# A change to a kernel

A Trainium2 kernel in raw Bass. Each change is traced through the code before it is run; then its result is given, and at the end why.

## The inputs

The reference program's inputs, by name, type and shape:

~~~text
x: float32 [2, 512, 128]
ctx_1024: float32 [2, 32, 128]
mask_BxS2_bf1: bool [2, 32]
g_xattn: float32 [1]
g_ffn: float32 [1]
L0_xattn_ln_x_g: float32 [128]
L0_xattn_ln_x_b: float32 [128]
L0_xattn_ln_l_g: float32 [128]
L0_xattn_ln_l_b: float32 [128]
L0_xattn_qn_g: float32 [64]
L0_xattn_kn_g: float32 [64]
L0_xattn_Wq: float32 [128, 1024]
L0_xattn_Wkv: float32 [128, 2048]
L0_xattn_Wout: float32 [1024, 128]
L0_xattn_bout: float32 [128]
L0_ffn_kernel_router_DE: float32 [128, 8]
L0_ffn_kernel_gating_EDF: float32 [8, 128, 256]
L0_ffn_kernel_up_EDF: float32 [8, 128, 256]
L0_ffn_kernel_down_EFD: float32 [8, 256, 128]
~~~

## The kernel

This version passes the check below. Parts that the changes do not touch are left out, as marked.

~~~python
from contextlib import ExitStack
import concourse.bass as bass
from concourse import mybir
P = 128
F32 = mybir.dt.float32
F32R = mybir.dt.float32r
F16 = mybir.dt.float16
BF16 = mybir.dt.bfloat16
U8 = mybir.dt.uint8
ALU = mybir.AluOpType
ACT = mybir.ActivationFunctionType
AX_X = mybir.AxisListType.X
LN_EPS = 1e-5
RMS_EPS = 1e-8
V_SCALE = 32.0
MASKED = 1e30
def flamingo_gated_block(nc, x, ctx_in, mask, g_xattn, g_ffn, ln_x_g, ln_x_b, ln_l_g, ln_l_b, qn_g, kn_g,
                         Wq, Wkv, Wout, bout, router, w_gate, w_up, w_down, out):
    B, N, D = x.shape
    C = ctx_in.shape[1]
    DH = qn_g.shape[0]
    INNER = Wq.shape[1]
    H = INNER // DH
    HG = 4
    NG = H // HG
    GC = HG * DH
    QT = N // P
    T = B * QT
    UNITS = B * NG
    SLOTS = 8 * UNITS
    E, _, F = w_gate.shape
    FC = F // P
    W3 = 3 * GC
    BC = B * C
    VW = 2 * DH + 1
    M_ROWS = DH + HG
    with ExitStack() as ctx:
        def sb(name, shape, dt):
            return ctx.enter_context(nc.sbuf_tensor(name, shape, dt))
        def ps(name, shape, dt):
            return ctx.enter_context(nc.psum_tensor(name, shape, dt))
        def sem(name):
            return ctx.enter_context(nc.semaphore(name))
# ... lines 44 to 47 left out
        tv = ps("tv", [P, 512], F32)
        o_ps = [ps(f"o_ps{k}", [P, 512], F32) for k in range(2)]
# ... lines 50 to 70 left out
        gu_hi = [sb(f"gu_hi{k}", [P, E * F], F16) for k in range(2)]
        wd_hi = sb("wd_hi", [P, E * FC * D], F16)
        stats = sb("stats", [P, T + 1, 6], F32)
        moments = sb("moments", [P, T + 1, 2], F32)
# ... lines 75 to 80 left out
        LNW = B * N + P
        lnT_hi = sb("lnT_hi", [P, LNW], F16)
        lnT_lo = sb("lnT_lo", [P, LNW], F16)
        squares = sb("squares", [P, 2, 512], F32)
        sumsq = sb("sumsq", [P, QT, 8], F32)
        meansq = sb("meansq", [P, QT, 8], F32)
        rms_r = sb("rms_r", [P, QT, 8], F32)
        qk = [sb(f"qk{k}", [P, 512], F32) for k in range(2)]
        HL = [sb(f"hl{k}", [P, 2, 4, N], F16) for k in range(2)]
        W1 = [sb(f"w1_{k}", [P, 4, 2, N], F16) for k in range(2)]
        W2 = [sb(f"w2_{k}", [P, 4, 2, N], F16) for k in range(2)]
        v_flat = [sb(f"v{k}", [P, QT * 2 * HG * VW], F16) for k in range(2)]
        V = [v[:, :].rearrange("p (t h c) -> p t h c", t=QT, c=VW) for v in v_flat]
        kc_sq = sb("kc_sq", [BC, 16], F32)
        kc_ms = sb("kc_ms", [BC, 16], F32)
        kc_r = sb("kc_r", [BC, 16], F32)
        kc_hl = sb("kc_hl", [P, 2, H // 2, BC], F16)
        vc = sb("vc", [BC, H, VW], F16)
        K1c = [sb(f"k1c{k}", [P, 640], F16) for k in range(2)]
        K2c = [sb(f"k2c{k}", [P, 640], F16) for k in range(2)]
        Vbd = [sb(f"vbd{k}", [P, HG, VW], F16) for k in range(2)]
        nm_main = sb("nm_main", [P, 2, HG, QT], F32)
        nm_ctx = sb("nm_ctx", [P, 2, HG, QT], F32)
        nm16 = sb("nm16", [P, QT, HG], F16)
        nmT = sb("nmT", [HG, QT, P], F16)
        NP = 4
        p = [sb(f"p{k}", [P, 1024], F32) for k in range(NP)]
        p_hi = [p[k][:, :].bitcast(BF16).rearrange("p (n two) -> p n two", two=2)[:, :, 1] for k in range(NP)]
        p_lo = [sb(f"p_lo{k}", [P, 1024], F16) for k in range(NP)]
        pc = [sb(f"pc{k}", [P, 512], F32) for k in range(2)]
        pc_hi = [pc[k][:, :].bitcast(BF16).rearrange("p (n two) -> p n two", two=2)[:, :, 1] for k in range(2)]
        pc_lo = [sb(f"pc_lo{k}", [P, 512], F16) for k in range(2)]
        inv = sb("inv", [P, 2, QT], F32)
        o_sb = [sb(f"o_sb{k}", [P, QT, INNER], F32) for k in range(B)]
# ... lines 115 to 117 left out
        x2T = lnT
        x2T_hi, x2T_lo = (sb(f"x2T_{n}", [P, B * N], F16) for n in ("hi", "lo"))
        sqc, kcn = p[2], p[3]
        copies = [p_lo[k][:, :].bitcast(F32) for k in range(NP)]
# ... lines 122 to 130 left out
        NH = 3
# ... lines 132 to 140 left out
        whi_ok, wlo_ok = sem("whi_ok"), sem("wlo_ok")
        bn_ok, var_ok, lnr_ok, newton = sem("bn_ok"), sem("var_ok"), sem("lnr_ok"), sem("newton")
        z_ok, zT_ok, lnT_ok, lnhi_ok, lnlo_ok = (sem(n) for n in ("z_ok", "zT_ok", "lnT_ok", "lnhi_ok", "lnlo_ok"))
        qk_mm, sq_ok, ss_ok, ms_ok, rr_ok, norm_ok = (sem(n) for n in (
            "qk_mm", "sq_ok", "ss_ok", "ms_ok", "rr_ok", "norm_ok"))
        qkT_ok, hi_ok, lo_ok, v_mm, vhi_ok, vlo_ok = (sem(n) for n in (
            "qkT_ok", "hi_ok", "lo_ok", "v_mm", "vhi_ok", "vlo_ok"))
        ln1_step, z1_ok, ln1hi_ok, ln1lo_ok = (sem(n) for n in ("ln1_step", "z1_ok", "ln1hi_ok", "ln1lo_ok"))
        f32_ok, lop_ok, vf32_ok, vlop_ok = (sem(n) for n in ("f32_ok", "lop_ok", "vf32_ok", "vlop_ok"))
        w1_ok, w2_ok, sh_ok = ([sem(f"{n}{k}") for k in range(2)] for n in ("w1_ok", "w2_ok", "sh_ok"))
        kc_ok, vbd_ok = ([sem(f"{n}{k}") for k in range(2)] for n in ("kc_ok", "vbd_ok"))
        ck_mm, cv_mm, csq_ok, css_ok, cms_ok, crr_ok, cnorm_ok, ckT_ok, ckhi_ok, cklo_ok, cvhi_ok, cvlo_ok = (
            sem(n) for n in ("ck_mm", "cv_mm", "csq_ok", "css_ok", "cms_ok", "crr_ok", "cnorm_ok", "ckT_ok", "ckhi_ok",
                             "cklo_ok", "cvhi_ok", "cvlo_ok"))
        s_ok, mx_ok, cs_ok, cmx_ok, nm_ok, nmT_ok, nmc_ok = (sem(n) for n in (
            "s_ok", "mx_ok", "cs_ok", "cmx_ok", "nm_ok", "nmT_ok", "nmc_ok"))
        st_ok, exp_ok, plo_ok, pv_ok = (sem(n) for n in ("st_ok", "exp_ok", "plo_ok", "pv_ok"))
        cst_ok, cexp_ok, cplo_ok = (sem(n) for n in ("cst_ok", "cexp_ok", "cplo_ok"))
        inv_ok, o_ok = sem("inv_ok"), sem("o_ok")
        oT_mm, oTa_ok, y_mm, x1_ok = (sem(n) for n in ("oT_mm", "oTa_ok", "y_mm", "x1_ok"))
        gate_ok, z2b_ok = sem("gate_ok"), sem("z2b_ok")
        z2_ok, z2T_ok, x2T_ok, x2hi_ok, x2lo_ok, logit_ok = (sem(n) for n in (
            "z2_ok", "z2T_ok", "x2T_ok", "x2hi_ok", "x2lo_ok", "logit_ok"))
        rt_step, rt_exp_in, rt_exp, w_ok = sem("rt_step"), sem("rt_exp_in"), sem("rt_exp"), sem("w_ok")
        wsp_hi, wsp_lo, g_mm, u_mm, th_ok, gt_ok, hid_ok, hhi_ok, hlo_ok, d_mm, y_ok = (sem(n) for n in (
            "wsp_hi", "wsp_lo", "g_mm", "u_mm", "th_ok", "gt_ok", "hid_ok", "hhi_ok", "hlo_ok", "d_mm", "y_ok"))
        out_ok = sem("out_ok")
        def need(eng, s, count):
            if count > 0:
                eng.wait_ge(s, count)
        FIRST, LAST = -4, SLOTS + 4
        def batch(u):
            return u // NG
        def group(u):
            return u % NG
        qk_at = {8 * u - 20 + 2 * t: QT * u + t for u in range(2, UNITS) for t in range(QT)}
        t_at = {8 * u - 18 + 2 * t: QT * u + t for u in range(2, UNITS) for t in range(QT)}
        v_at = {16 * w - 13 + 4 * t: QT * w + t for w in range(1, UNITS // 2) for t in range(QT)}
        W_AT = {8 * u - 8 if u else FIRST: u for u in range(UNITS)}
        KC_AT = {8 * u - 7 if u else FIRST: u for u in range(UNITS)}
        VBD_AT = {8 * u - 4 if u else -1: u for u in range(UNITS)}
# ... lines 182 to 185 left out
        def s_pair(n):
            j = n + 11
            return j if 8 <= j < SLOTS else None
        def need_lo(eng, k):
            need(eng, lo_ok, min(k, QT) + max(k - 2 * QT, 0))
            need(eng, lop_ok, min(k, 2 * QT) - QT)
        def need_vlo(eng, k):
            need(eng, vlop_ok, min(k, QT))
            need(eng, vlo_ok, k - QT)
        def need_tv(eng, n):
            need(eng, vf32_ok, QT)
            need(eng, lo_ok, QT + len([m for m in t_at if m < n]))
            need(eng, vlo_ok, len([m for m in v_at if m < n]))
        W_PARTS = ([(0, 0, 2 * GC)] + [(g, GC, GC) for g in range(1, NG)] + [(1, 0, GC)]
                   + [(g, 2 * GC, GC) for g in range(NG)] + [(g, 0, GC) for g in range(2, NG)])
        W_ALL = len(W_PARTS)
        def is_slot(n):
            return 0 <= n < SLOTS
        def head_done(n):
            m = n - 3
            return m // 2 if is_slot(m) and m % 2 == 1 and n - 1 == m + 2 else None
        def qk_bank(tau):
            return big[:, 512 * (tau % QT):512 * (tau % QT + 1)] if tau < 2 * QT else pj[:, :]
        def turn_bank(tau):
            return (o_ps[tau % 2] if tau < 2 * QT else tv)[:, :]
        def first_v_bank(t):
            return (pj, tv)[t % 2][:, :]
        def ctx_banks():
            return tv, pj
        def o_part(G, q):
            return o_ps[G % 2][:, (DH + 1) * q:(DH + 1) * (q + 1)]
        OUT_AT = {49 + 2 * t: t for t in range(QT)}
        NORM_AT = 59
        O_ORDER = list(range(2 * QT)) + [2 * QT + 2 * t + h for h in range(2) for t in range(QT)]
        TURN_AT = {49 + i: i for i in range(3 * QT)}
        ROUTE_AT = {64: 0, 65: 1}
        HALF = INNER // 2
        def turned_o():
            return tv[:, 0:HALF]
        def o_half(j):
            return o_sb[j // (2 * QT)][:, j // 2 % QT, j % 2 * HALF:(j % 2 + 1) * HALF]
        def y_bank(t):
            return pj[:, t % QT * D:(t % QT + 1) * D]
        def logits(b):
            return tv[:, 0:QT * E]
        PART = 512
        PARTS = [(k, c) for k in (0, 2, 1) for c in range(E * F // PART)]
        SPLIT_AT = {49 + i: i for i in range(len(PARTS))}
        def expert_part(i):
            k, c = PARTS[i]
            cols = slice(c * PART, (c + 1) * PART)
            w, hi, lo = ((wg, gu_hi[0], gu_lo[0]), (wu, gu_hi[1], gu_lo[1]), (wd, wd_hi, wd_lo))[k]
            return w[:, cols], hi[:, cols], lo[:, cols]
        CH_B0A, CH_CTX, CH_B0B, CH_B1A, CH_2A, CH_2B, CH_B1B = range(7)
        CHAIN_ROWS = [P, BC, P, P, P, P]
        CHAIN_COLS = [QT, 1, QT, QT, QT, QT]
        XSLOTS = E * B * FC
        def is_xslot(n):
            return 0 <= n < XSLOTS
        def expert_of(n):
            return n // FC % E, n // (E * FC), n % FC
        TURN_X = {2 + t: 3 * QT + t for t in range(QT)}
        RES_X = {4 + t: QT + t for t in range(QT)}
        Z_X, ROWS_X, LOGIT_X = 8, 9, 11
# ... lines 250 to 252 left out
        def _(sp):
# ... lines 254 to 268 left out
            for h in range(HG):
                sp.dma_start(mask_cu[C * h:C * (h + 1), :], mask.rearrange("b c -> c b"),
                             allow_slow_non_contiguous=True).then_inc(mask_in, 16)
            sp.dma_start(bout_b[:, :], bout.partition_broadcast(P)).then_inc(rest_in, 16)
            sp.dma_start(wr[:, :], router).then_inc(rest_in, 16)
            sp.dma_start(wout[:, :, :], Wout.rearrange("(c p) d -> p c d", p=P)).then_inc(rest_in, 16)
            def slot(n):
                if n in W_AT:
                    u = W_AT[n]
                    need(sp, st_ok, 8 * (u - 1))
                    need(sp, cst_ok, u - 1)
                    sp.wait_ge(hi_ok, QT * (u + 1))
                    w1, w2, hl = W1[u % 2], W2[u % 2], HL[u % 2]
                    for odd in range(2):
                        rows = slice(DH * odd, DH * (odd + 1))
                        sp.dma_start(w1[0:DH, :, odd, :], hl[rows, 0, :, :]).then_inc(w1_ok[u % 2], 16)
                        sp.dma_start(w1[DH:P, 0:2, odd, :], hl[rows, 0, 0:2, :]).then_inc(w1_ok[u % 2], 16)
                    need_lo(sp, QT * (u + 1))
                    for odd in range(2):
                        rows = slice(DH * odd, DH * (odd + 1))
                        sp.dma_start(w1[DH:P, 2:4, odd, :], hl[rows, 1, 2:4, :]).then_inc(w1_ok[u % 2], 16)
                    for odd in range(2):
                        rows = slice(DH * odd, DH * (odd + 1))
                        sp.dma_start(w2[0:DH, 0:2, odd, :], hl[rows, 1, 0:2, :]).then_inc(w2_ok[u % 2], 16)
                        sp.dma_start(w2[0:DH, 2:4, odd, :], hl[rows, 0, 2:4, :]).then_inc(w2_ok[u % 2], 16)
                if n in KC_AT:
                    u = KC_AT[n]
# ... lines 296 to 325 left out
                if n == 46:
                    sp.wait_ge(w2_ok[0], 64 * (UNITS // 2))
                    sp.wait_ge(w1_ok[0], 96 * (UNITS // 2))
                    sp.wait_ge(s_ok, 8 * (UNITS - 1))
                    sp.dma_start(wg.rearrange("p (e f) -> p e f", e=E), w_gate.rearrange("e d f -> d e f")).then_inc(wg_in, 16)
# ... lines 331 to 334 left out
                if n == 54:
                    sp.wait_ge(w2_ok[1], 64 * (UNITS // 2))
                    sp.wait_ge(w1_ok[1], 96 * (UNITS // 2))
                    sp.wait_ge(s_ok, 8 * UNITS)
                    sp.dma_start(wu.rearrange("p (e f) -> p e f", e=E), w_up.rearrange("e d f -> d e f")).then_inc(wu_in, 16)
# ... lines 340 to 347 left out
        def _(pool):
# ... lines 349 to 358 left out
            def rsqrt(c):
                r, n = CHAIN_ROWS[c], CHAIN_COLS[c]
                pool.wait_ge(var_ok, c + 1)
                nc.gpsimd.tensor_tensor(ln_r[0:r, c, 0:n], ln_v[0:r, c, 0:n], power[0:r, 0:n], ALU.pow).then_inc(lnr_ok, 1)
            def weights_lo(i):
                g, first, width = W_PARTS[i]
                pool.wait_ge(whi_ok, g + 1)
                cols = slice(g * W3 + first, g * W3 + first + width)
                nc.gpsimd.tensor_tensor(wqkv_lo[:, cols], wqkv[:, cols], wqkv_hi[:, cols], ALU.subtract).then_inc(wlo_ok, 1)
            def inverse_rms(tau):
                pool.wait_ge(ms_ok, tau + 1)
                need(pool, norm_ok, tau - QT + 1)
                nc.gpsimd.tensor_tensor(rms_r[:, tau % QT, :], meansq[:, tau % QT, :], power[:, 0:8],
                                        ALU.pow).then_inc(rr_ok, 1)
            one = ident[0:HG, 0:HG]
            def one_hot(k):
                pool.wait_ge(const_z, 7 if k else 3)
                pool.wait_ge(ident_h_ok, 1)
                if k:
                    pool.wait_ge(rr_ok, 2 * QT + 2)
                nc.gpsimd.tensor_copy(W2[k][DH:M_ROWS, 2:4, :, :].rearrange("p a e n -> p (a e) n"),
                                      one.unsqueeze(2).broadcast_to([HG, HG, N])).then_inc(onehot_ok, 1)
                pool.wait_ge(onehot_ok, 2 * k + 1)
                nc.gpsimd.tensor_copy(K2c[k][DH:M_ROWS, :].rearrange("p (h c) -> p h c", h=HG)[:, :, 0:C],
                                      one.unsqueeze(2).broadcast_to([HG, HG, C])).then_inc(onehot_ok, 1)
                pool.wait_ge(onehot_ok, 2 * k + 2)
            nc.gpsimd.memset(K2c[0][:, :], 0.0).then_inc(const_z, 1)
            one_hot(0)
            rsqrt(CH_B0A)
            rsqrt(CH_CTX)
            rsqrt(CH_B0B)
            for k in range(2):
                nc.gpsimd.memset(K1c[k][:, :], 0.0)
            pool.wait_ge(z_ok, 1 + QT)
            weights_lo(0)
            for k in range(2):
                nc.gpsimd.memset(Vbd[k][:, :, :], 0.0).then_inc(const_z, 1)
            pool.wait_ge(lnlo_ok, 2)
            for i in range(1, NG):
                weights_lo(i)
            inverse_rms(0)
            inverse_rms(1)
            weights_lo(NG)
            inverse_rms(2)
            inverse_rms(3)
            pool.wait_ge(cms_ok, 1)
# ... lines 405 to 413 left out
            for t in range(QT):
                toks = slice(t * P, (t + 1) * P)
                pool.wait_ge(f32_ok, t + 1)
                nc.gpsimd.tensor_tensor(HL[1][:, 1, :, toks], copies[t % 2].rearrange("p (c n) -> p c n", c=4),
                                        HL[1][:, 0, :, toks], ALU.subtract).then_inc(lop_ok, 1)
            for t in range(QT):
                pool.wait_ge(vf32_ok, t + 1)
                nc.gpsimd.tensor_tensor(V[0][:, t, :, DH + 1:VW], copies[2 + t % 2].rearrange("p (h d) -> p h d", d=DH),
                                        V[0][:, t, :, 0:DH], ALU.subtract).then_inc(vlop_ok, 1)
            def link(ins):
                pool_step[0] += 1
                ins.then_inc(ln1_step, 1)
                pool.wait_ge(ln1_step, pool_step[0])
            pool_step = [0]
            def second_entry_norm():
                rsqrt(CH_B1A)
                pool.wait_ge(lnr_ok, CH_B1A + 1)
                r, t, tok = ln_r[:, CH_B1A, :], ln_t[:, CH_B1B, :, :], slice(QT, T)
                link(nc.gpsimd.tensor_tensor(t[:, 0, :], r, r, ALU.mult))
                link(nc.gpsimd.tensor_tensor(t[:, 1, :], t[:, 0, :], moments[:, tok, 1], ALU.mult))
                link(nc.gpsimd.tensor_scalar(ln_v[:, CH_B1B, :], t[:, 1, :], LN_EPS, None, ALU.add))
                link(nc.gpsimd.tensor_tensor(t[:, 2, :], ln_v[:, CH_B1B, :], power[:, 0:QT], ALU.pow))
                link(nc.gpsimd.tensor_tensor(ln_s[:, tok], r, t[:, 2, :], ALU.mult))
                link(nc.gpsimd.tensor_tensor(t[:, 0, :], moments[:, tok, 0], ln_s[:, tok], ALU.mult))
                link(nc.gpsimd.tensor_scalar(ln_b[:, :], t[:, 0, :], -1.0, None, ALU.mult))
            def second_scale(b):
                c = CH_2A + b
                rsqrt(c)
                pool.wait_ge(lnr_ok, c + 1)
                link(nc.gpsimd.tensor_tensor(ln_t[:, c, 0, :], moments[:, b * QT:(b + 1) * QT, 0], ln_r[:, c, :], ALU.mult))
                nc.gpsimd.tensor_scalar(ln_t[:, c, 1, :], ln_t[:, c, 0, :], -1.0, None, ALU.mult).then_inc(z2b_ok, 1)
# ... lines 445 to 472 left out
            def expert_slot(n):
                m = n - 1
                if is_xslot(m):
                    pool.wait_ge(hhi_ok, m + 1)
                    need(pool, d_mm, m + 1 - NH)
                    nc.gpsimd.tensor_tensor(hid_lo[m % NH], hid[m % NH], hid_hi[m % NH], ALU.subtract).then_inc(hlo_ok, 1)
                if n == Z_X - 1:
                    second_scale(1)
# ... lines 481 to 483 left out
        def _(act):
# ... lines 485 to 490 left out
            def weights_hi(g):
                act.wait_ge(w0_in if g == 0 else w_in, 32 if g == 0 else 48)
                nc.scalar.copy(wqkv_hi[:, g * W3:(g + 1) * W3], wqkv[:, g * W3:(g + 1) * W3]).then_inc(whi_ok, 1)
            def with_gain(k, bank, cols, g):
                act.wait_ge(zT_ok, k + 1)
                w = cols.stop - cols.start
                nc.scalar.activation(lnT[:, cols], bank[:, 0:w], ACT.Identity, scale=gains[:, g:g + 1],
                                     bias=gains[:, g + 1:g + 2]).then_inc(lnT_ok, 1)
            def squared(tau):
                act.wait_ge(qk_mm, tau + 1)
                need(act, ss_ok, tau - 1)
                nc.scalar.activation(squares[:, tau % 2, :], qk_bank(tau), ACT.Square).then_inc(sq_ok, 1)
            def high_halves(tau):
                u, t = tau // QT, tau % QT
                act.wait_ge(qkT_ok, tau + 1)
                if tau == 0:
                    act.wait_ge(q_gain_ok, 1)
                if t == 0:
                    need(act, w1_ok[u % 2], 96 * (u // 2))
                    need(act, w2_ok[u % 2], 64 * (u // 2))
                    need(act, s_ok, 8 * (u - 1))
                tr = turn_bank(tau).rearrange("p (c n) -> p c n", c=4)
                toks = slice(t * P, (t + 1) * P)
                nc.scalar.activation(HL[u % 2][:, 0, 0:2, toks], tr[:, 0:2, :], ACT.Copy, scale=q_gain[:, 0:1])
                nc.scalar.copy(HL[u % 2][:, 0, 2:4, toks], tr[:, 2:4, :]).then_inc(hi_ok, 1)
                if u == 1:
                    need(act, lop_ok, t - 1)
                    f = copies[t % 2].rearrange("p (c n) -> p c n", c=4)
                    nc.scalar.activation(f[:, 0:2, :], tr[:, 0:2, :], ACT.Copy, scale=q_gain[:, 0:1])
                    nc.scalar.copy(f[:, 2:4, :], tr[:, 2:4, :]).then_inc(f32_ok, 1)
            weights_hi(0)
            act.wait_ge(gains_in, 16 * 4)
            with_gain(0, tv, slice(B * N, B * N + BC), 2)
            with_gain(1, pj, slice(0, N), 0)
            for g in range(1, NG):
                weights_hi(g)
            def context_squares():
                act.wait_ge(ck_mm, 1)
                for k, bank in enumerate(ctx_banks()):
                    nc.scalar.activation(sqc[0:BC, 512 * k:512 * (k + 1)], bank[0:BC, :], ACT.Square).then_inc(csq_ok, 1)
# ... lines 531 to 535 left out
            squared(4)
            squared(5)
            high_halves(2)
            high_halves(3)
            squared(6)
            squared(7)
            act.wait_ge(gates_in, 32)
            nc.scalar.activation(gates_t[:, :], gates[:, :], ACT.Tanh).then_inc(gate_ok, 1)
            high_halves(4)
            high_halves(5)
            act.wait_ge(ckT_ok, 1)
            nc.scalar.copy(kc_hl[:, 0, :, :], tv[:, :].rearrange("p (c n) -> p c n", n=BC)).then_inc(ckhi_ok, 1)
            high_halves(6)
            high_halves(7)
            act.wait_ge(cv_mm, 1)
            nc.scalar.activation(vc[:, :, 0:DH], st_ps[0:BC, :].rearrange("p (h d) -> p h d", d=DH), ACT.Copy,
                                 scale=V_SCALE).then_inc(cvhi_ok, 1)
            for t in range(QT):
                act.wait_ge(v_mm, t + 1)
                nc.scalar.activation(V[0][:, t, :, 0:DH], first_v_bank(t).rearrange("p (h d) -> p h d", d=DH), ACT.Copy,
                                     scale=V_SCALE).then_inc(vhi_ok, 1)
                need(act, vlop_ok, t - 1)
                nc.scalar.activation(copies[2 + t % 2], first_v_bank(t), ACT.Copy, scale=V_SCALE).then_inc(vf32_ok, 1)
            def evacuate(i):
                j = O_ORDER[i]
                act.wait_ge(oT_mm, i + 1)
                nc.scalar.copy(o_half(j), turned_o()).then_inc(oTa_ok, 1)
            def second_z(b):
                act.wait_ge(z2b_ok, b + 1)
                c = CH_2A + b
                for t in range(QT):
                    nc.scalar.activation(z[:, b * QT + t, :], x1[:, b * QT + t, :], ACT.Identity, scale=ln_r[:, c, t:t + 1],
                                         bias=ln_t[:, c, 1, t:t + 1]).then_inc(z2_ok, 1)
            def second_rows(b):
                act.wait_ge(z2T_ok, b + 1)
                nc.scalar.copy(x2T[:, b * N:(b + 1) * N], tv[:, :]).then_inc(x2T_ok, 1)
                act.wait_ge(x2T_ok, b + 1)
                nc.scalar.copy(x2T_hi[:, b * N:(b + 1) * N], x2T[:, b * N:(b + 1) * N]).then_inc(x2hi_ok, 1)
            def route_exp(b, k):
                tok = slice(b * QT, (b + 1) * QT)
                act.wait_ge(rt_exp_in, 2 * b + k + 1)
                o, a = (rs[:, 5, tok], rs[:, 4, tok]) if k else (rt[:, 1, tok, :], rt[:, 0, tok, :])
                nc.scalar.activation(o, a, ACT.Exp).then_inc(rt_exp, 1)
            def slot(n):
# ... lines 580 to 586 left out
                if n - 1 in cst_at:
# ... lines 588 to 591 left out
                    nc.scalar.activation(pc[u % 2][:, :], o_ps[0][:, :], ACT.Exp,
                                         bias=mask_c[:, batch(u):batch(u) + 1]).then_inc(cexp_ok, 1)
                if n in t_at:
                    high_halves(t_at[n])
# ... lines 596 to 611 left out
                if n == LN1_AT + 5:
                    act.wait_ge(lnT_ok, 3)
                    nc.scalar.copy(lnT_hi[:, N:B * N], lnT[:, N:B * N]).then_inc(ln1hi_ok, 1)
                if n in nm_at:
                    u = nm_at[n]
# ... lines 617 to 627 left out
                if n in SPLIT_AT:
                    i = SPLIT_AT[n]
                    act.wait_ge((wg_in, wd_in, wu_in)[i // 4], 16)
                    w, hi, _ = expert_part(i)
                    nc.scalar.copy(hi, w).then_inc(wsp_hi, 1)
                if n == SLOTS + 1:
                    route_exp(0, 0)
            for n in range(FIRST, LAST):
                slot(n)
            def expert_slot(n):
# ... lines 638 to 644 left out
                if is_xslot(m):
                    act.wait_ge(hid_ok, m + 1)
                    need(act, d_mm, m + 1 - NH)
                    nc.scalar.copy(hid_hi[m % NH], hid[m % NH]).then_inc(hhi_ok, 1)
                if n in TURN_X:
                    evacuate(TURN_X[n])
# ... lines 651 to 661 left out
        def _(dve):
            def norm_stats(k, rows, src):
                nc.vector.bn_stats(stats[0:rows, k, :], src).then_inc(bn_ok, 1)
            def norm_moments(k, rows, done):
                dve.wait_ge(bn_ok, done)
                return nc.vector.bn_aggr(moments[0:rows, k, :], stats[0:rows, k, :])
            step = [0]
            def link(ins):
                step[0] += 1
                ins.then_inc(newton, 1)
                dve.wait_ge(newton, step[0])
            def first_norm(b, c):
                tiles = range(b * QT, (b + 1) * QT)
                dve.wait_ge(x_in if b == 0 else x_in2, 16)
                done = bn[0]
                for t in tiles:
                    norm_stats(t, P, x_sb[:, t, :])
                    bn[0] += 1
                for k, t in enumerate(tiles):
                    last = norm_moments(t, P, done + k + 1)
                link(last)
                nc.vector.tensor_scalar(ln_v[:, c, :], moments[:, b * QT:(b + 1) * QT, 1], LN_EPS, None,
                                        ALU.add).then_inc(var_ok, 1)
            def second_norm(b, c1, c2):
                var = moments[:, b * QT:(b + 1) * QT, 1]
                dve.wait_ge(lnr_ok, c1 + 1)
                link(nc.vector.tensor_tensor(ln_t[:, c2, 0, :], ln_r[:, c1, :], ln_r[:, c1, :], ALU.mult))
                link(nc.vector.tensor_tensor(ln_t[:, c2, 1, :], ln_t[:, c2, 0, :], var, ALU.mult))
                nc.vector.tensor_scalar(ln_v[:, c2, :], ln_t[:, c2, 1, :], LN_EPS, None, ALU.add).then_inc(var_ok, 1)
            def normalise(b, c1, c2):
                dve.wait_ge(lnr_ok, c2 + 1)
                link(nc.vector.tensor_tensor(ln_s[:, b * QT:(b + 1) * QT], ln_r[:, c1, :], ln_r[:, c2, :], ALU.mult))
                for t in range(b * QT, (b + 1) * QT):
                    nc.vector.tensor_scalar(z[:, t, :], x_sb[:, t, :], moments[:, t, 0:1], ln_s[:, t:t + 1],
                                            ALU.subtract, ALU.mult).then_inc(z_ok, 1)
            def split_ln(k, cols):
                dve.wait_ge(lnT_ok, k + 1)
                nc.vector.tensor_copy(lnT_hi[:, cols], lnT[:, cols]).then_inc(lnhi_ok, 1)
                dve.wait_ge(lnhi_ok, k + 1)
                nc.vector.tensor_tensor(lnT_lo[:, cols], lnT[:, cols], lnT_hi[:, cols],
                                        ALU.subtract).then_inc(lnlo_ok, 1)
# ... lines 703 to 720 left out
            def mean_squares(tau):
                dve.wait_ge(sq_ok, tau + 1)
                nc.vector.tensor_reduce(sumsq[:, tau % QT, :], squares[:, tau % 2, :].rearrange("p (h d) -> p h d", d=DH),
                                        AX_X, ALU.add).then_inc(ss_ok, 1)
                dve.wait_ge(ss_ok, tau + 1)
                need(dve, rr_ok, tau - QT + 1)
                nc.vector.tensor_scalar(meansq[:, tau % QT, :], sumsq[:, tau % QT, :], 1.0 / DH, RMS_EPS ** 2,
                                        ALU.mult, ALU.max).then_inc(ms_ok, 1)
            def normalise_qk(tau):
                dve.wait_ge(rr_ok, tau + 1)
                need(dve, qkT_ok, tau - 1)
                nc.vector.tensor_tensor(qk[tau % 2][:, :].rearrange("p (h d) -> p h d", d=DH),
                                        qk_bank(tau).rearrange("p (h d) -> p h d", d=DH),
                                        rms_r[:, tau % QT, :].unsqueeze(2).broadcast_to([P, 8, DH]),
                                        ALU.mult).then_inc(norm_ok, 1)
            def low_halves(tau):
                u, t = tau // QT, tau % QT
                dve.wait_ge(hi_ok, tau + 1)
                tr = turn_bank(tau).rearrange("p (c n) -> p c n", c=4)
                toks = slice(t * P, (t + 1) * P)
                for k, gain in enumerate((q_gain[:, 0:1], 1.0)):
                    last = nc.vector.scalar_tensor_tensor(
                        out=HL[u % 2][:, 1, 2 * k:2 * k + 2, toks], in0=tr[:, 2 * k:2 * k + 2, :], scalar=gain,
                        in1=HL[u % 2][:, 0, 2 * k:2 * k + 2, toks], op0=ALU.mult, op1=ALU.subtract)
                last.then_inc(lo_ok, 1)
            def maximum(j):
                u, c, q = j // 8, j % 8 // QT, j % QT
                dve.wait_ge(s_ok, j + 1)
                nc.vector.tensor_reduce(nm_main[:, u % 2, 2 * c:2 * c + 2, q], s2_ps.rearrange("p (k n) -> p k n", k=2), AX_X,
                                        ALU.max, negate=True).then_inc(mx_ok, 1)
            for tau in range(QT):
                mean_squares(tau)
# ... lines 753 to 784 left out
            normalise_qk(5)
            dve.wait_ge(ckhi_ok, 1)
            nc.vector.tensor_tensor(kc_hl[:, 1, :, :], tv[:, :].rearrange("p (c n) -> p c n", n=BC),
                                    kc_hl[:, 0, :, :], ALU.subtract).then_inc(cklo_ok, 1)
            normalise_qk(6)
            normalise_qk(7)
# ... lines 791 to 811 left out
            def second_lo(b):
                cols = slice(b * N, (b + 1) * N)
                dve.wait_ge(x2hi_ok, b + 1)
                nc.vector.tensor_tensor(x2T_lo[:, cols], tv[:, :], x2T_hi[:, cols],
                                        ALU.subtract).then_inc(x2lo_ok, 1)
            rstep = [0]
            def rlink(ins):
                rstep[0] += 1
                ins.then_inc(rt_step, 1)
                dve.wait_ge(rt_step, rstep[0])
# ... lines 822 to 824 left out
                def r(k):
                    return rt[:, k, tok, :]
                def v(k):
                    return rs[:, k, tok]
                def over(k):
                    return v(k).unsqueeze(2).broadcast_to([P, QT, E])
# ... lines 831 to 863 left out
            def slot(n):
                G, j = head_done(n), s_pair(n)
                if n - 3 in OUT_AT:
                    residual(OUT_AT[n - 3])
                if n - 1 in cs_at:
                    u = cs_at[n - 1]
                    dve.wait_ge(cs_ok, u + 1)
                    nc.vector.tensor_reduce(o_ps[0][:, 0:HG * QT], o_ps[0][:, :].rearrange("p (k c) -> p k c", c=C), AX_X,
                                            ALU.max, negate=True).then_inc(cmx_ok, 1)
                    dve.wait_ge(cmx_ok, u + 1)
                    dve.wait_ge(mx_ok, 8 * (u + 1))
                    need(dve, nmT_ok, u)
                    nc.vector.tensor_tensor(nm16[:, :, :].rearrange("p q h -> p h q"), nm_main[:, u % 2, :, :],
                                            o_ps[0][:, 0:HG * QT].rearrange("p (h q) -> p h q", h=HG),
                                            ALU.min).then_inc(nm_ok, 1)
                if G is not None:
                    u, h = G // HG, G % HG
                    dve.wait_ge(pv_ok, 2 * G + 2)
                    o4 = o_ps[G % 2][:, 0:QT * (DH + 1)].rearrange("p (q d) -> p q d", q=QT)
                    nc.vector.reciprocal(inv[:, G % 2, :].unsqueeze(2), o4[:, :, DH:DH + 1]).then_inc(inv_ok, 1)
                    dve.wait_ge(inv_ok, G + 1)
                    if batch(u) == 1 and group(u) == 0 and h == 0:
                        dve.wait_ge(wlo_ok, W_ALL)
                    if G == 2 * HG:
                        dve.wait_ge(ln1lo_ok, 1)
                    col = (group(u) * HG + h) * DH
                    nc.vector.tensor_tensor(o_sb[batch(u)][:, :, col:col + DH], o4[:, :, 0:DH],
                                            inv[:, G % 2, :].unsqueeze(2).broadcast_to([P, QT, DH]),
                                            ALU.mult).then_inc(o_ok, 1)
# ... lines 893 to 957 left out
        def _(pe):
            pe.wait_ge(ident_h_ok, 1)
            pe.wait_ge(z_ok, 1)
            nc.tensor.transpose(tv[:, 0:BC], z[0:BC, T, :], ident[0:BC, 0:BC]).then_inc(zT_ok, 1)
            def turn_rows(b, bank):
                for t in range(QT):
                    pe.wait_ge(z1_ok if b else z_ok, t + 1 if b else 1 + t + 1)
                    last = nc.tensor.transpose(bank[:, t * P:(t + 1) * P], z[:, b * QT + t, :], ident[:, :])
                last.then_inc(zT_ok, 1)
            turn_rows(0, pj)
            pe.wait_ge(ident_h_ok, 2)
            def project(out_ap, toks, w):
                if isinstance(w, tuple):
                    hi, lo = (m[:, :].rearrange("p (g k c) -> p g k c", g=NG, k=3)[:, w[0]:w[0] + w[1], 2, :]
                              for m in (wqkv_hi, wqkv_lo))
                else:
                    hi, lo = wqkv_hi[:, w], wqkv_lo[:, w]
                nc.tensor.matmul(out_ap, lnT_hi[:, toks], hi, start=True, stop=False)
                nc.tensor.matmul(out_ap, lnT_hi[:, toks], lo, start=False, stop=False)
                return nc.tensor.matmul(out_ap, lnT_lo[:, toks], hi, start=False, stop=True)
            def project_tile(tau, out_ap, c0, cols):
                u, t = tau // QT, tau % QT
                first = batch(u) * N + t * P
                return project(out_ap, slice(first, first + P), slice(group(u) * W3 + c0, group(u) * W3 + c0 + cols))
# ... lines 982 to 1013 left out
            def turn_rows2(b):
                for t in range(QT):
                    pe.wait_ge(z2_ok, b * QT + t + 1)
                    last = nc.tensor.transpose(tv[:, t * P:(t + 1) * P], z[:, b * QT + t, :], ident[:, :])
                last.then_inc(z2T_ok, 1)
            def router_logits(b):
                pe.wait_ge(x2T_ok, b + 1)
                pe.wait_ge(x2lo_ok, b + 1)
                for t in range(QT):
                    toks = slice((b * QT + t) * P, (b * QT + t + 1) * P)
                    nc.tensor.matmul(logits(b)[:, t * E:(t + 1) * E], x2T[:, toks], wr[:, :], start=True,
                                     stop=True).then_inc(logit_ok, 1)
            def values(o_of, ph, cols, vh, vl, start):
                for q in range(QT):
                    c = slice(cols.start + q * P, cols.start + (q + 1) * P)
                    nc.tensor.matmul(o_of(q), ph[:, c], vh, start=start and q == 0, stop=False, skip_group_check=True)
                    nc.tensor.matmul(o_of(q)[:, 0:DH], ph[:, c], vl, start=False, stop=False, skip_group_check=True)
            def values_lo(o_of, pl, cols, vh):
                for q in range(QT):
                    c = slice(cols.start + q * P, cols.start + (q + 1) * P)
                    last = nc.tensor.matmul(o_of(q), pl[:, c], vh, start=False, stop=True, skip_group_check=True)
                return last
            def turn_tile(tau):
                pe.wait_ge(norm_ok, tau + 1)
                tr = turn_bank(tau)
                for c in range(4):
                    last = nc.tensor.transpose(tr[:, c * P:(c + 1) * P], qk[tau % 2][:, c * P:(c + 1) * P], ident[:, :])
                last.then_inc(qkT_ok, 1)
            def score(j):
                u, c, q = j // 8, j % 8 // QT, j % QT
                if j == 0:
                    pe.wait_ge(norm_ok, QT)
                if j % 8 == 0:
                    pe.wait_ge(hi_ok, QT * (u + 1))
                need(pe, mx_ok, j)
                for r in range(2):
                    rows = slice(DH * r, DH * (r + 1))
                    last = nc.tensor.matmul(s2_ps[:, 512 * r:512 * (r + 1)], HL[u % 2][rows, 0, c, q * P:(q + 1) * P],
                                            HL[u % 2][rows, 0, 2 + c, :], start=True, stop=True)
                last.then_inc(s_ok, 1)
            ctx_rows = slice(B * N, B * N + P)
            def first_values(t):
                project(first_v_bank(t), slice(t * P, (t + 1) * P), (0, 2)).then_inc(v_mm, 1)
# ... lines 1057 to 1101 left out
            def times_values(m):
                u, h, i = m // 8, m % 8 // 2, m % 2
                G = m // 2
# ... lines 1105 to 1112 left out
                def o_of(q):
                    return o_part(G, q)
# ... lines 1115 to 1118 left out
                if i == 1:
                    v = Vbd[u % 2][:, h, :]
                    if h == 0:
                        pe.wait_ge(vbd_ok[u % 2], 64 * (u // 2 + 1))
                        pe.wait_ge(cplo_ok, u + 1)
                    values(o_of, pc_hi[u % 2], slice(0, 512), v[:, 0:DH + 1], v[:, DH + 1:VW], False)
                    values_lo(o_of, pc_lo[u % 2], slice(0, 512), v[:, 0:DH + 1])
                pe.wait_ge(plo_ok, m + 1)
                for k in range(2):
                    v = V[u // 2 % 2][:, 2 * i + k, HG * (u % 2) + h, :]
                    last = values_lo(o_of, p_lo[m % NP], slice(512 * k, 512 * (k + 1)), v[:, 0:DH + 1])
                last.then_inc(pv_ok, 1)
            def slot(n):
                if is_slot(n):
                    u, h, i = n // 8, n % 8 // 2, n % 2
                    if n % 8 == 0:
                        pe.wait_ge(w2_ok[u % 2], 64 * (u // 2 + 1))
                        pe.wait_ge(sh_ok[u % 2], 16 * (u // 2 + 1))
                    if n == 0:
                        pe.wait_ge(onehot_ok, 2)
                        pe.wait_ge(cvlo_ok, 1)
                    if n == 8:
                        pe.wait_ge(onehot_ok, 4)
                    need(pe, exp_ok, n)
                    w1, w2 = W1[u % 2], W2[u % 2]
                    for k in range(2):
                        o = st_ps[:, 512 * k:512 * (k + 1)]
                        keys = slice((2 * i + k) * P, (2 * i + k + 1) * P)
                        nc.tensor.matmul(o, w1[:, 2 + h // 2, h % 2, keys], w1[:, h // 2, h % 2, :], start=True, stop=False)
                        last = nc.tensor.matmul(o, w2[0:M_ROWS, 2 + h // 2, h % 2, keys], w2[0:M_ROWS, h // 2, h % 2, :],
                                                start=False, stop=True)
                    last.then_inc(st_ok, 1)
                j = s_pair(n)
# ... lines 1152 to 1169 left out
                if n in v_at:
                    k = v_at[n]
                    w, t = k // QT, k % QT
                    need_tv(pe, n)
                    if w == NG // 2:
                        pe.wait_ge(ln1lo_ok, 1)
                    g, first = 2 * w % NG, 2 * w // NG * N + t * P
                    project(tv[:, :], slice(first, first + P), (g, 2)).then_inc(v_mm, 1)
                if is_slot(n - 2):
                    times_values(n - 2)
                if n == LN1_AT + 4:
                    need_tv(pe, n)
                    turn_rows(1, tv)
                if n in cs_at:
                    u = cs_at[n]
                    pe.wait_ge(kc_ok[u % 2], 96 * (u // 2 + 1))
                    pe.wait_ge(w1_ok[u % 2], 96 * (u // 2 + 1))
                    if u:
                        pe.wait_ge(o_ok, HG * (u - 1) + 1)
                    else:
                        pe.wait_ge(mask_ok, 1)
                        pe.wait_ge(f32_ok, QT)
                    nc.tensor.matmul(o_ps[0][:, :].rearrange("p (k c) -> p k c", c=C), ones_row[:, :],
                                     mask_row[:, batch(u), :].unsqueeze(1).broadcast_to([1, HG * QT, C]), start=True, stop=False,
                                     skip_group_check=True)
                    for h in range(HG):
                        for q in range(QT):
                            c = (h * QT + q) * C
                            last = nc.tensor.matmul(o_ps[0][:, c:c + C], W1[u % 2][:, h // 2, h % 2, q * P:(q + 1) * P],
                                                    K1c[u % 2][:, 160 * h:160 * h + C], start=False, stop=True,
                                                    skip_group_check=True)
                    last.then_inc(cs_ok, 1)
                if n in nm_at:
                    u = nm_at[n]
                    pe.wait_ge(nm_ok, u + 1)
                    for q in range(QT):
                        last = nc.tensor.transpose(o_ps[0][0:HG, 64 * q:64 * (q + 1)].bitcast(F16), nm16[:, q, :],
                                                   ident_h[:, :])
                    last.then_inc(nmT_ok, 1)
                if n in cst_at:
                    u = cst_at[n]
                    if u:
                        pe.wait_ge(o_ok, HG * (u - 1) + 3)
                    else:
                        pe.wait_ge(nmc_ok, 1)
                    for w, k, rows in ((W1, K1c, P), (W2, K2c, M_ROWS)):
                        for h in range(HG):
                            last = nc.tensor.matmul(o_ps[0][C * h:C * (h + 1), :], k[u % 2][0:rows, 160 * h:160 * h + C],
                                                    w[u % 2][0:rows, h // 2, h % 2, :], start=(w is W1), stop=(w is W2))
                    last.then_inc(cst_ok, 1)
                if n - 1 in TURN_AT:
                    project_o(TURN_AT[n - 1])
                if n in TURN_AT:
                    turn_o(TURN_AT[n])
                if n == NORM_AT + 2:
                    pe.wait_ge(oTa_ok, 3 * QT)
                    turn_rows2(0)
                if n == NORM_AT + 4:
                    router_logits(0)
            def gate_up(n):
# ... lines 1230 to 1239 left out
                for k, done in enumerate((g_mm, u_mm)):
                    o = scores[n % 2][:, k * 512:(k + 1) * 512]
                    nc.tensor.matmul(o, gu_hi[k][:, w], x2T_hi[:, toks], start=True, stop=False)
                    nc.tensor.matmul(o, gu_hi[k][:, w], x2T_lo[:, toks], start=False, stop=False)
                    nc.tensor.matmul(o, gu_lo[k][:, w], x2T_hi[:, toks], start=False, stop=True).then_inc(done, 1)
            def down(m):
                e, half, c = expert_of(m)
# ... lines 1247 to 1282 left out
_INS = ['x', 'ctx_1024', 'mask_BxS2_bf1', 'g_xattn', 'g_ffn', 'L0_xattn_ln_x_g', 'L0_xattn_ln_x_b', 'L0_xattn_ln_l_g',
# ... lines 1284 to 1286 left out
_OUTS = [((2, 512, 128), 'float32')]
def kernel(**inputs):
# ... lines 1289 to 1294 left out
    for name in _INS:
        a = _np.ascontiguousarray(inputs[name])
        arrays[f"in_{name}_dram"] = a
        args.append(nc.dram_tensor(f"in_{name}_dram", a.shape, _mybir.dt.from_np(a.dtype), kind="ExternalInput").ap())
    for k, (shape, dtype) in enumerate(_OUTS):
        dt = _mybir.dt.from_np(_np.dtype(dtype))
        args.append(nc.dram_tensor(f"out_{k}_dram", shape, dt, kind="ExternalOutput").ap())
# ... lines 1302 to 1306 left out
~~~

## The check

Each version is built for the chip and then run in the instruction-level simulator with its race detector on. The run must end, and the outputs must be finite and agree with the reference within bounds. A version can fail by a data race, a semaphore race, a deadlock, NaN or inf, wrong values, a read of memory that it has not written, or a refusal by the build. The simulator fills memory that was never written with NaN and refuses most reads of bytes that still belong to an earlier tile.

## Change 1, to the kernel above

~~~diff
--- before.py
+++ after.py
@@ -95,6 +95,7 @@
         kc_ms = sb("kc_ms", [BC, 16], F32)
         kc_r = sb("kc_r", [BC, 16], F32)
         kc_hl = sb("kc_hl", [P, 2, H // 2, BC], F16)
+        kc2 = sb("kc2", [P, H // 2, B, 2, C], F16)
         vc = sb("vc", [BC, H, VW], F16)
         K1c = [sb(f"k1c{k}", [P, 640], F16) for k in range(2)]
         K2c = [sb(f"k2c{k}", [P, 640], F16) for k in range(2)]
@@ -165,6 +166,7 @@
         wsp_hi, wsp_lo, g_mm, u_mm, th_ok, gt_ok, hid_ok, hhi_ok, hlo_ok, d_mm, y_ok = (sem(n) for n in (
             "wsp_hi", "wsp_lo", "g_mm", "u_mm", "th_ok", "gt_ok", "hid_ok", "hhi_ok", "hlo_ok", "d_mm", "y_ok"))
         out_ok = sem("out_ok")
+        kc2_z, kc2_ok = sem("kc2_z"), sem("kc2_ok")
         def need(eng, s, count):
             if count > 0:
                 eng.wait_ge(s, count)
@@ -389,6 +391,7 @@
             rsqrt(CH_B0B)
             for k in range(2):
                 nc.gpsimd.memset(K1c[k][:, :], 0.0)
+            nc.gpsimd.memset(kc2[:, :, :, :, :], 0.0).then_inc(kc2_z, 1)
             pool.wait_ge(z_ok, 1 + QT)
             weights_lo(0)
             for k in range(2):
@@ -509,6 +512,7 @@
                     need(act, w1_ok[u % 2], 96 * (u // 2))
                     need(act, w2_ok[u % 2], 64 * (u // 2))
                     need(act, s_ok, 8 * (u - 1))
+                    need(act, cs_ok, u - 1)
                 tr = turn_bank(tau).rearrange("p (c n) -> p c n", c=4)
                 toks = slice(t * P, (t + 1) * P)
                 nc.scalar.activation(HL[u % 2][:, 0, 0:2, toks], tr[:, 0:2, :], ACT.Copy, scale=q_gain[:, 0:1])
@@ -547,6 +551,12 @@
             nc.scalar.copy(kc_hl[:, 0, :, :], tv[:, :].rearrange("p (c n) -> p c n", n=BC)).then_inc(ckhi_ok, 1)
             high_halves(6)
             high_halves(7)
+            act.wait_ge(kc2_z, 1)
+            act.wait_ge(ckhi_ok, 1)
+            for r in range(2):
+                rows = slice(DH * r, DH * (r + 1))
+                nc.scalar.copy(kc2[rows, :, :, r, :], kc_hl[rows, 0, :, :].rearrange("p c (b k) -> p c b k", b=B)
+                               ).then_inc(kc2_ok, 1)
             act.wait_ge(cv_mm, 1)
             nc.scalar.activation(vc[:, :, 0:DH], st_ps[0:BC, :].rearrange("p (h d) -> p h d", d=DH), ACT.Copy,
                                  scale=V_SCALE).then_inc(cvhi_ok, 1)
@@ -873,8 +883,9 @@
                     dve.wait_ge(cmx_ok, u + 1)
                     dve.wait_ge(mx_ok, 8 * (u + 1))
                     need(dve, nmT_ok, u)
-                    nc.vector.tensor_tensor(nm16[:, :, :].rearrange("p q h -> p h q"), nm_main[:, u % 2, :, :],
-                                            o_ps[0][:, 0:HG * QT].rearrange("p (h q) -> p h q", h=HG),
+                    nc.vector.tensor_tensor(nm16[:, :, :].rearrange("p q (c r) -> p c r q", r=2),
+                                            nm_main[:, u % 2, :, :].rearrange("p (c r) q -> p c r q", r=2),
+                                            o_ps[0][:, 0:HG * QT].rearrange("p (c q r) -> p c r q", q=QT, r=2),
                                             ALU.min).then_inc(nm_ok, 1)
                 if G is not None:
                     u, h = G // HG, G % HG
@@ -1134,6 +1145,7 @@
                     if n % 8 == 0:
                         pe.wait_ge(w2_ok[u % 2], 64 * (u // 2 + 1))
                         pe.wait_ge(sh_ok[u % 2], 16 * (u // 2 + 1))
+                        pe.wait_ge(w1_ok[u % 2], 96 * (u // 2 + 1))
                     if n == 0:
                         pe.wait_ge(onehot_ok, 2)
                         pe.wait_ge(cvlo_ok, 1)
@@ -1182,22 +1194,22 @@
                     turn_rows(1, tv)
                 if n in cs_at:
                     u = cs_at[n]
-                    pe.wait_ge(kc_ok[u % 2], 96 * (u // 2 + 1))
-                    pe.wait_ge(w1_ok[u % 2], 96 * (u // 2 + 1))
+                    pe.wait_ge(hi_ok, QT * (u + 1))
                     if u:
                         pe.wait_ge(o_ok, HG * (u - 1) + 1)
                     else:
                         pe.wait_ge(mask_ok, 1)
                         pe.wait_ge(f32_ok, QT)
+                        pe.wait_ge(kc2_ok, 2)
                     nc.tensor.matmul(o_ps[0][:, :].rearrange("p (k c) -> p k c", c=C), ones_row[:, :],
                                      mask_row[:, batch(u), :].unsqueeze(1).broadcast_to([1, HG * QT, C]), start=True, stop=False,
                                      skip_group_check=True)
-                    for h in range(HG):
+                    for c in range(HG // 2):
                         for q in range(QT):
-                            c = (h * QT + q) * C
-                            last = nc.tensor.matmul(o_ps[0][:, c:c + C], W1[u % 2][:, h // 2, h % 2, q * P:(q + 1) * P],
-                                                    K1c[u % 2][:, 160 * h:160 * h + C], start=False, stop=True,
-                                                    skip_group_check=True)
+                            first = (c * QT + q) * 2 * C
+                            last = nc.tensor.matmul(o_ps[0][:, first:first + 2 * C], HL[u % 2][:, 0, c, q * P:(q + 1) * P],
+                                                    kc2[:, 2 * group(u) + c, batch(u), :, :].rearrange("p r k -> p (r k)"),
+                                                    start=False, stop=True, skip_group_check=True)
                     last.then_inc(cs_ok, 1)
                 if n in nm_at:
                     u = nm_at[n]
@@ -1212,6 +1224,7 @@
                         pe.wait_ge(o_ok, HG * (u - 1) + 3)
                     else:
                         pe.wait_ge(nmc_ok, 1)
+                    pe.wait_ge(kc_ok[u % 2], 96 * (u // 2 + 1))
                     for w, k, rows in ((W1, K1c, P), (W2, K2c, M_ROWS)):
                         for h in range(HG):
                             last = nc.tensor.matmul(o_ps[0][C * h:C * (h + 1), :], k[u % 2][0:rows, 160 * h:160 * h + C],
~~~

### Trace

**Step 1, the diff in order.**
- New SBUF buffer `kc2` [P, H//2, B, 2, C] F16.
- New semaphores `kc2_z`, `kc2_ok`.
- Pool: memset of `kc2` to 0, raises `kc2_z`.
- ACT `high_halves`, t == 0: extra wait `cs_ok` >= u-1.
- ACT after `high_halves(7)`: two copies `kc_hl` -> `kc2`, raising `kc2_ok`.
- DVE: the `nm16` minimum is reindexed to (c r q) views.
- PE slot start: extra wait on `w1_ok`.
- PE context scores: operands become `HL` and `kc2`, 8 matmuls of 64 columns instead of 16 of 32. Waits on `kc_ok` and `w1_ok` leave; `hi_ok` and `kc2_ok` enter.
- PE `cst`: gains the `kc_ok` wait.

**Step 2, sizes.** `squares` has 512 columns for 8 heads, so DH = 64, GC = 256, M_ROWS = 68. `o_ps` viewed as (HG*QT, C) over 512 columns gives C = 32, BC = 64. The slot constants (49, 59, 64) fit SLOTS = 64, UNITS = 8, NG = 4, H = 16. `kc2` is 8*2*2*32 F16 = 2048 bytes per partition. The full SBUF total cannot be formed, since many allocations are left out; growth is small. Two more semaphores join a list whose printed part is under the 256 on the core, of which some are reserved.

**Step 3, are the `kc2` contents right?** The r = 0 copy writes `kc2[0:64, :, :, 0, :]`, the r = 1 copy `kc2[64:128, :, :, 1, :]`. Source `kc_hl[rows, 0]` is (c, b*C+k), split as (b k). Both sides have shape 64 x 8 x 2 x 32 and the same partitions. The other quarters stay zero from the memset, so each chunk is block diagonal. First read for u = 0, c = 0 is chunk 0, batch 0; middle u = 5 reads chunks 2 and 3 of batch 1; last u = 7, c = 1 is chunk 2*3+1 = 7, batch 1. All are in range. `HL[:, 0, c]` holds head 2c on rows 0:64 and 2c+1 on 64:128, as the SP lines `w1[0:DH, :, odd, :], hl[rows, 0, :, :]` show. Heads match.

**Step 4, who writes `kc2` before PE reads it?** Pool memset raises `kc2_z`; ACT does `act.wait_ge(kc2_z, 1)` and `act.wait_ge(ckhi_ok, 1)`, so both the zeros and `kc_hl` have landed. PE waits `kc2_ok` 2 at u = 0, and the count 2 needs both copies. Later units follow in PE order. Nothing printed writes `kc2` again. Does the ACT wait stall a cycle? The memset precedes Pool's wait on `z_ok`, and `ckhi_ok` is ACT's own earlier increment. PE at u = 0 already waited `f32_ok` 4, whose last increment is in `high_halves(7)`, directly before the new copies. No cycle arises.

**Step 5, output columns.** `first = (c*4+q)*64`: first 0, middle (c=1, q=0) 256, last (c=1, q=3) 448 to 512. Columns are (c, q, r, k), inside one 2 KiB bank. The mask matmul with start=True covers all 512 columns with the same 32 values per block, so relabelling blocks is harmless; the later matmuls add. After the reduce, column 8c+2q+r holds (c, q, r). The view `"p (c q r) -> p c r q"` matches that. `nm_main` with h = 2c+r and `nm16` with (c r) agree. Each operand has three free dimensions, and the Trainium skill describes the tensor-tensor layout as three 3-D patterns. Only one tensor input is in PSUM, which its PSUM page requires.

**Step 6, numbers.** The removed product used `K1c` with all P rows, so it probably also included the low half of k. The new one is q_hi times k_hi only. This feeds only the shift in `nm16`, used for both main and context exponents, so a small shift error cancels in the division by the column sum. The main maximum also uses only high halves. No wrong values follow.

**Step 7, removed waits.** `W1` on PE: slot 8u now waits `w1_ok`. Is there an earlier reader? `cst` reads `W2` rows 64:68 with no wait of its own on `sh_ok`, which is only awaited at slot 8u, so it must sit at or after that slot; the exact `cst_at` is left out. `K1c`/`K2c` reads in `cst` have the moved `kc_ok` wait, and the SP refill of `W1` waits `cst_ok`, later on PE than the old `cs`. These close.

**Step 8, does `HL` get overwritten while `cs` reads it?** Unit u's `high_halves` overwrites what `cs` of unit u-2 read: `need(act, cs_ok, u - 1)` covers units 0 to u-2. For u = 2 the count is 1, for u = 7 it is 6. RAW: `hi_ok` >= 4(u+1) on PE, already met by `score(8u)` at slot 8u-11.

Deadlock? `cs_at` is left out, but `cs` needs `o_ok` 4(u-1)+1 (DVE slot 8u-4) and must precede the next use of `o_ps[0]` at PE slot 8u-2. So `cs` of u-2 sits at about 8u-20 or 8u-19, before ACT's slot 8u-18. For u = 2, `cs` of unit 0 must be at or before slot -1, because slot 0 awaits `sh_ok`; its exact place is unseen. ACT at -2 also already needs PE's turn of that same slot. No cycle is shown.

**Step 9, the end of `HL`.** At n == 46 SP waits `w2_ok[0]`, `w1_ok[0]`, `s_ok` 56, then loads `wg`. Those are exactly the former readers of `HL[0]`; `wg` has 2048 fp32 columns = 8192 bytes, the size of `HL[0]` (2*4*512*2). So `wg` seems to lie on `HL[0]`, and `wu` on `HL[1]` at n == 54; the definition is left out. `cs` of unit 6 is a new reader at slot 44 or 45, and `s_ok` 56 is raised by score 55 at slot 44, ahead of `cs` in the slot. No printed wait there names `cs_ok`.

Is there an indirect order? The chain `cs` -> `cs_ok` -> DVE `nm_ok` -> PE `nmT_ok` -> ACT `nmc_ok` -> the `sh_ok` DMA. `nm` must also be at slot 44 or 45, as `o_ps[0]` is reused at 46. If SP issues that shift DMA by slot 46, its wait lies earlier in SP's order and closes this, as it would for 52/53 against 54. Those lines (296 to 325) are left out. The 46 and 54 placement, 8u-2, suits that, but it is not proved.

**Step 10, weighing.** Layout, zeroing, waits and reuse inside the slots all close. The riskiest new access is PE's read of `HL`, closed against ACT by `need(act, cs_ok, u - 1)`. Against the `wg`/`wu` loads it rests on an unseen shift-DMA wait; if that is absent, a data race comes first. The forecast is a pass, with that race as the main alternative.

Verdict before the run: it passes the check (chance of passing: 69 in 100).

### Result

The version passed the check. It also gave the right result on a Trainium2 chip.

## Why change 1 passed

A near version failed with a data race:

~~~text
PsumBankConflict: PSUM bank conflict (core 0): DVE READ(tv) and the earlier Activation READ(tv) both use PSUM bank 5, partitions 0-31, and nothing orders them: the earlier instruction is Activation instruction #42 and engine DVE is only synchronized with Activation instructions through #41.
Prior Instruction I-909 : ACT TensorCopy wait:S[kc2_z]>=1 out=[dt.float16@kc2_set:[[1024, 64], [64, 16], [1, 32]]] in=[dt.float32@tv_set:[[512, 64], [1, 512]]]  update:S[kc2_ok]++1
[cut]
~~~

From that version to this one:

~~~diff
--- before.py
+++ after.py
@@ -550,11 +550,12 @@
             act.wait_ge(ckT_ok, 1)
             nc.scalar.copy(kc_hl[:, 0, :, :], tv[:, :].rearrange("p (c n) -> p c n", n=BC)).then_inc(ckhi_ok, 1)
+            high_halves(6)
+            high_halves(7)
             act.wait_ge(kc2_z, 1)
+            act.wait_ge(ckhi_ok, 1)
             for r in range(2):
                 rows = slice(DH * r, DH * (r + 1))
-                nc.scalar.copy(kc2[rows, :, :, r, :], tv[rows, :].rearrange("p (c b k) -> p c b k", c=H // 2, b=B)
+                nc.scalar.copy(kc2[rows, :, :, r, :], kc_hl[rows, 0, :, :].rearrange("p c (b k) -> p c b k", b=B)
                                ).then_inc(kc2_ok, 1)
-            high_halves(6)
-            high_halves(7)
             act.wait_ge(cv_mm, 1)
             nc.scalar.activation(vc[:, :, 0:DH], st_ps[0:BC, :].rearrange("p (h d) -> p h d", d=DH), ACT.Copy,
~~~

The easiest place to break was the source that ACT reads to fill `kc2`. The context keys turned in `tv` are read by ACT into `kc_hl[:, 0]`, then by DVE, which only does `dve.wait_ge(ckhi_ok, 1)` before subtracting `kc_hl` from `tv`. That wait covers the ACT copy that raises `ckhi_ok`, and no later ACT instruction.

The near version filled `kc2` from `tv[rows, :]` after that increment. Its message names the pair: the ACT TensorCopy from `tv_set` into `kc2_set`, I-909, and a DVE read of `tv` in bank 5, partitions 0-31. DVE is synchronized through ACT instruction #41, likely the `ckhi_ok` copy, while the conflict is with #42.

Here the copies read `kc_hl[rows, 0, :, :]`, in SBUF, after `act.wait_ge(ckhi_ok, 1)`. The last ACT read of those keys in `tv` is thus the one DVE waits for; ACT and DVE then only share reads of `kc_hl[:, 0]`. `high_halves(6)` and `high_halves(7)` use `o_ps`.

The rule is in the message and the Trainium skill's PSUM page: two engines on one bank and quadrant collide, even when both only read.

The trace in hindsight. The trace reached the pass without naming the tempting fault, a late ACT read of `tv` beside DVE's; Step 4 only notes that `kc_hl` has landed. Steps 4, 5 and 8 decide the rest.

Step 9 is false in "exactly the former readers of `HL[0]`": DVE's `low_halves` also reads `HL[u % 2][:, 0, ...]`, covered because SP runs `need_lo` before the later W DMAs.

Steps 6 (low half in `K1c`), 7 (`cst_at`, `sh_ok`), 8 (`cs_at`, the turn at -2) and 9 (the `wg` overlay, the shift DMA) rest on left-out lines. The result settles that no race between `cs` and the `wg` or `wu` loads was flagged, and that the cheaper maximum holds on these inputs; which unseen wait orders the loads stays unseen.

To carry over. When a copy out of a PSUM bank is added after an increment that already releases another engine to that bank, check that the other engine's wait covers the new access, reads included, or take the data from the SBUF copy.
